# A change to a kernel

A Trainium2 kernel in raw Bass. Each change is traced through the code before it is run; then its result is given, and at the end why.

## The inputs

From the reference program:

~~~python
kernel_name = 'mk_metaformer_d1_conv_nhwc256_r2_977fab'
~~~

The reference program's inputs, by name, type and shape:

~~~text
x: float32 [4, 32, 32, 128]
L0_conv_w_offset: float32 [3, 3, 128, 27]
L0_conv_b_offset: float32 [27]
L0_conv_filt: float32 [128, 128, 3, 3]
L0_ffn_gate_w: float32 [128, 8]
L0_ffn_gate_b: float32 [8]
L0_ffn_W1: float32 [8, 128, 256]
L0_ffn_b1: float32 [8, 256]
L0_ffn_W2: float32 [8, 256, 128]
L0_ffn_b2: float32 [8, 128]
~~~

## The kernel

This version passes the check below. Parts that the changes do not touch are left out, as marked.

~~~python
from contextlib import ExitStack
import concourse.bass as bass
from concourse import mybir
F32 = mybir.dt.float32
BF16 = mybir.dt.bfloat16
I32 = mybir.dt.int32
U32 = mybir.dt.uint32
ALU = mybir.AluOpType
ACT = mybir.ActivationFunctionType
AX_X = mybir.AxisListType.X
P = 128
IMAGES, SIDE = 4, 32
C = 128
TAPS = 9
OFFS = 3 * TAPS
TILE = 4
TILES = SIDE // TILE
BANDS = IMAGES * SIDE // TILE
BPI = BANDS // IMAGES
REACH = 2
HALO = REACH + 1
WIN = TILE + 2 * HALO
Q = WIN * WIN
PADDED = SIDE + 2 * HALO
BORDER_ROWS = PADDED - 1
HATS = 2 * WIN
PARTS = 3
SLOT = PARTS * HATS
# ... lines 29 to 32 left out
EXPERTS, HID = 8, 256
HALVES = HID // P
BLOCK = 256
SUBS = BLOCK // P
REGION = P * BANDS + BLOCK
BLOCKS = (2 * P * BANDS + EXPERTS * (BLOCK - 1)) // BLOCK
ROW = C + 1
# ... lines 40 to 46 stand in the diff
T_BLKROW = T_BLK + BLOCKS
T_COLS = T_BLKROW + BLOCKS
# ... lines 49 to 52 left out
def window_constants():
# ... lines 54 to 60 left out
    rel = np.zeros((P, TAPS, 2, WIN), np.float32)
    rel[:, :, 0, :] = (dy[:, None] + ky[None, :] + HALO)[:, :, None] - j
    rel[:, :, 1, :] = (dx[:, None] + kx[None, :] + HALO)[:, :, None] - j
    spread = np.zeros((2, PARTS, 2, WIN, 2, 2, Q), np.float32)
    q = np.arange(Q)
    for odd in range(2):
        for part in range(PARTS):
            spread[odd, part, 0, q // WIN, odd, 0, q] = 1
            spread[odd, part, 1, q % WIN, odd, 1, q] = 1
    spread = spread.reshape(2 * SLOT, 4 * Q)
# ... lines 71 to 78 left out
    table = np.concatenate([
        e, e * REGION, np.arange(P * BANDS // BLOCK) * BLOCK, np.tril(np.ones((EXPERTS, EXPERTS))).ravel(),
        np.arange(BLOCKS), np.arange(BLOCKS) * BLOCK]).astype(np.float32)
    token = np.arange(BANDS)[None, :, None] * P + p[:, None, None]
    dest = (token + np.arange(2) * (P * BANDS)).astype(np.int32)
    padding = np.zeros((P, SUBS, ROW), np.int32)
    padding[:, :, C] = 2 * P * BANDS + np.arange(SUBS) * P + p[:, None]
    return {
        "rel": rel.reshape(P, TAPS * HATS),
        "spread": spread,
# ... lines 89 to 91 left out
        "before": np.triu(np.ones((P, P), np.float32), 1),
        "table": np.broadcast_to(table, (P, T_COLS)).copy(),
        "dest": dest,
        "padding": padding,
    }
def program(nc, x_rows, x_tiles, w_offset, b_offset, filt, gate_w, gate_b, experts,
            rel, spread, fold, base, ident, before, table, dest, padding, out):
    with ExitStack() as ctx:
        def sb(name, shape, dt=F32):
            return ctx.enter_context(nc.sbuf_tensor(name, shape, dt))
        def sem(name):
            return ctx.enter_context(nc.semaphore(name))
        xpad = nc.dram_tensor("xpad", [IMAGES, PADDED, PADDED, C], F32, kind="Internal").ap()
        routed = nc.dram_tensor("routed", [EXPERTS * REGION + BLOCK, ROW], F32, kind="Internal").ap()
        result = nc.dram_tensor("result", [2 * P * BANDS + BLOCK, C], F32, kind="Internal").ap()
        rel_sb = sb("rel_sb", [P, TAPS * HATS])
        spread_f = sb("spread_f", [2 * SLOT, 4, Q])
        spread_sb = sb("spread_sb", [2 * SLOT, 4, Q], BF16)
        fold_sb = sb("fold_sb", [P, OFFS])
        ident_sb = sb("ident_sb", [P, P])
        identb_sb = sb("identb_sb", [P, P], BF16)
        before_f = sb("before_f", [P, P])
        before_sb = sb("before_sb", [P, P], BF16)
        every_sb = sb("every_sb", [P, P], BF16)
        table_sb = sb("table_sb", [P, T_COLS])
        dest_sb = sb("dest_sb", [P, BANDS, 2], I32)
        padding_sb = sb("padding_sb", [P, SUBS, ROW], I32)
        woff_sb = sb("woff_sb", [C, TAPS, 32])
        boff_sb = sb("boff_sb", [P, OFFS])
        filt_sb = sb("filt_sb", [C, TAPS, C])
        gw_sb = sb("gw_sb", [C, EXPERTS])
        gb_sb = sb("gb_sb", [P, EXPERTS])
        w_all = sb("w_all", [P, EXPERTS, WROW])
# ... lines 125 to 130 stand in the diff
        x1 = sb("x1", [P, BANDS, C])
        xnT = sb("xnT", [C, 2, SIDE + 2, SIDE + 2])
# ... lines 133 to 141 left out
        near_n = sb("near_n", [P, IMAGES])
# ... lines 143 to 150 left out
        S = sb("S", [Q, 2, TAPS * P])
        xwin = sb("xwin", [Q, 2, TILES, C])
# ... lines 153 to 171 left out
        corner = wide[:, :].rearrange("p (q k c) -> p q k c", q=4, k=TAPS)
# ... lines 173 to 182 left out
        slot = sb("slot", [P, 2, 2], U32)
        payload = sb("payload", [P, 2, 2, ROW])
        e_all = sb("e_all", [P, BANDS, EXPERTS])
        e_sum = sb("e_sum", [P, BANDS])
        share = sb("share", [P, 2, BANDS])
        count = sb("count", [1, EXPERTS])
        over_t = sb("over_t", [1, EXPERTS, P * BANDS // BLOCK])
# ... lines 190 to 194 left out
        blk_e = sb("blk_e", [1, BLOCKS])
        blk_first = sb("blk_first", [1, BLOCKS])
        blk_row = sb("blk_row", [1, BLOCKS])
        blk_i = sb("blk_i", [1, BLOCKS, 2], I32)
        pad_row = sb("pad_row", [1, EXPERTS], I32)
        w_blk = sb("w_blk", [P, RING, W_UP])
        rows_in = sb("rows_in", [P, RING, SUBS, ROW])
        to_a = sb("to_a", [P, RING, SUBS], I32)
        to_b = sb("to_b", [P, RING, SUBS], I32)
# ... lines 204 to 211 stand in the diff
        for name in (
            "settled tables_ready zeroed border_written x_in_0 x_in_1 x_in_2 x_in_3 x1_loaded experts_loaded early_loaded consts_loaded "
            "stats8 std8 rstd8 xn_ready xn_stored_first xn_stored_rest xnT_psum xnT_ready conv_psum conv_ready fold_psum "
            "offs_ready mask_ready near_ready near_psum far_ready dve_stat8 dve_hat dve_stat dve_rstd dve_slow "
            "pool_step dist_ready hat_ready hi_ready hat3_ready hatT_psum hatT_ready y_psum x_psum y_ready S_ready "
# ... lines 217 to 225 stand in the diff
        block = ctx.enter_context(nc.Block())
        def image_view(bank_ap):
# ... lines 228 to 231 left out
        def settle(eng):
            eng.sem_inc(s.settled, 1)
# ... lines 234 to 237 left out
        def block_loop(eng, step):
            for place in range(RING):
                step(0, place)
            with eng.Fori(1, TURNS - 1) as turn:
# ... lines 242 to 249 left out
        def is_last(turn, place):
            return isinstance(turn, int) and turn * RING + place == BLOCKS - 1
# ... lines 252 to 262 stand in the diff
        def at_least(eng, semaphore, value):
            if not isinstance(value, int) or value > 0:
# ... lines 265 to 270 stand in the diff
            sp.wait_ge(s.zeroed, 1)
            flat = xpad.rearrange("m r w c -> (m r w c)")
            row, edge = PADDED * C, HALO * C
            rest = HALO * row - edge
            for m in range(IMAGES):
                first = m * PADDED * row + HALO * row - edge
                sp.dma_start(flat[first:first + (SIDE + 1) * row].rearrange("(r n) -> r n", n=row)[:, 0:2 * edge],
                             zero[0:SIDE + 1, :]).then_inc(s.border_written, 16)
            for m in range(IMAGES + 1):
                lo = max(m * PADDED * row - rest, 0)
                hi = min(m * PADDED * row + rest, IMAGES * PADDED * row)
                sp.dma_start(flat[lo:hi].rearrange("(r n) -> r n", r=BORDER_ROWS), zero[:, 0:(hi - lo) // BORDER_ROWS]
                             ).then_inc(s.border_written, 16)
            for m in range(IMAGES):
                sp.wait_ge(s.xn_ready, m + 1)
                rows = xpad[m, HALO:HALO + SIDE, HALO:HALO + SIDE, :].rearrange("(b r) w c -> r w b c", r=TILE)
# ... lines 287 to 292 stand in the diff
                at_least(sp, s.samp_psum, 3 * (b - 1))
                for t in range(TILES):
                    sp.dma_start(xwin[:, par, t, :], xpad[image, bass.ds(row, WIN), TILE * t:TILE * t + WIN, :]
                                 ).then_inc((s.win_even, s.win_odd)[par], 16)
# ... lines 297 to 299 left out
            sp.wait_ge(s.xn_stored_rest, 16 * TILE * (IMAGES - 1))
            sp.wait_ge(s.consts_loaded, 16 * N_CONSTS)
            sp.dma_start(routed[EXPERTS * REGION:, :].rearrange("(j p) w -> p j w", p=P),
                         padding_sb[:, :, :].bitcast(F32)).then_inc(s.idle_written, 16)
            def load_experts(e):
                sp.dma_start(w_all[:, bass.ds(e, 2), :], experts[:, bass.ds(e, 2), :]).then_inc(s.experts_loaded, 16)
            load_experts(0)
            flag = is_far(sp)
            with sp.If(flag):
                with sp.Fori(0, BANDS) as b:
                    sp.wait_ge(s.base_free, b + 1)
                    sp.dma_start(base_sb[:, :], base[b]).then_inc(s.base_loaded, 16)
                with sp.Fori(1, IMAGES) as m:
                    load_experts(m * 2)
            with sp.Else():
                for b in range(2, BPI):
                    load_windows(b, b % 2, 0, TILE * b)
                with sp.Fori(1, IMAGES) as m:
# ... lines 318 to 328 stand in the diff
                at_least(sp, s.rowsT_psum, i - 2)
                at_least(sp, s.to_ready, i - 2)
# ... lines 331 to 339 stand in the diff
                for place in range(RING):
                    load_rows(turn, place)
            for slot in range(RING):
# ... lines 343 to 364 stand in the diff
            nc.gpsimd.memset(woff_sb[:, :, :], 0.0).then_inc(s.zeroed, 1)
            nc.gpsimd.memset(xnT[:, :, :, :], 0.0).then_inc(s.zeroed, 1)
            nc.gpsimd.memset(eps_c[:, :], LN_C_EPS).then_inc(s.zeroed, 1)
            nc.gpsimd.memset(eps_t[:, :], LN_T_EPS).then_inc(s.zeroed, 1)
            nc.gpsimd.memset(ones[:, :], 1.0).then_inc(s.zeroed, 1)
            nc.gpsimd.memset(mask[:, :, :, :], 1.0).then_inc(s.zeroed, 1)
# ... lines 371 to 376 stand in the diff
            nc.gpsimd.tensor_copy(before_sb[:, :], before_f[:, :]).then_inc(s.tables_ready, 1)
            def distances(b, par):
                o = offs[:, b, 0:2 * TAPS].rearrange("p (yx k one) -> p k yx one", yx=2, one=1)
                d = dist[:, par, :].rearrange("p (k yx j) -> p k yx j", k=TAPS, yx=2)
                r = rel_sb[:, :].rearrange("p (k yx j) -> p k yx j", k=TAPS, yx=2)
                nc.gpsimd.tensor_tensor(d, o.broadcast_to([P, TAPS, 2, WIN]), r, ALU.add
# ... lines 383 to 392 left out
            def pack(b, par):
                pool.wait_ge(s.xn2_ready, b + 1)
                settle(pool)
                at_least(pool, (s.scat_even, s.scat_odd)[par], (b // 2) * 32 if isinstance(b, int) else (b - par) * 16)
                if not isinstance(b, int):
                    settle(pool)
                nc.gpsimd.tensor_copy(payload[:, par, :, 0:C], xn2[:, par, :].unsqueeze(1).broadcast_to([P, 2, C])
                                      ).then_inc(s.payload_ready, 1)
                nc.gpsimd.tensor_copy(payload[:, par, :, C:C + 1].bitcast(I32), dest_sb[:, b, :].unsqueeze(2)
                                      ).then_inc(s.payload_ready, 1)
            def scatter(b, par):
# ... lines 404 to 407 left out
                for c2 in range(2):
                    nc.gpsimd.indirect_dma_start(
                        routed, bass.IndirectOffsetOnAxis(slot[:, par, c2:c2 + 1], 0), payload[:, par, c2, :], None
# ... lines 411 to 416 left out
            pool.wait_ge(s.offs_ready, IMAGES)
            flag = is_far(pool)
            with pool.If(flag):
                def gather(b, par):
                    pool.wait_ge(s.idx_ready, b + 1)
                    settle(pool)
                    for c4 in range(4):
                        for k in range(TAPS):
                            nc.gpsimd.indirect_dma_start(
                                corner[:, c4, k, :], None, xpad.rearrange("m r w c -> (m r w) c"),
                                bass.IndirectOffsetOnAxis(idx[:, c4, k:k + 1], 0)).then_inc(s.gathered, 16)
# ... lines 428 to 431 left out
                with pool.Fori(1, BANDS // 2) as i:
                    gather(i * 2, 0)
                    gather(i * 2 + 1, 1)
            with pool.Else():
# ... lines 436 to 448 left out
                with pool.Fori(0, PAIRS_OF_BANDS) as i:
# ... lines 450 to 453 left out
                scatter(BANDS - 3, 1)
                pack(BANDS - 2, 0)
# ... lines 456 to 461 stand in the diff
                settle(pool)
                for j in range(SUBS):
                    nc.gpsimd.indirect_dma_start(
                        result, bass.IndirectOffsetOnAxis(to_b[:, slot, j:j + 1].bitcast(U32), 0), y[:, slot, j, :],
                        None, bounds_check=2 * P * BANDS - 1, oob_is_err=False
                    ).then_inc(sent[slot], 16)
            with pool.Fori(0, TURNS) as turn:
                for place in range(RING):
                    send(turn, place)
        @block.scalar
# ... lines 472 to 494 stand in the diff
                nc.scalar.activation(sd8[:, bands], mv8[:, bands, 1], ACT.Sqrt, bias=eps_c[:, :]).then_inc(s.std8, 1)
            def evacuate_xnT(m):
                at_least(act, s.conv_psum, (m - 1) * 2)
                for h in range(2):
                    act.wait_ge(s.xnT_psum, m * 2 + h + 1)
                    nc.scalar.activation(xnT[:, m % 2, 1 + 16 * h:17 + 16 * h, 1:1 + SIDE], image_view(bank[h][:, :]),
                                         ACT.Copy).then_inc(s.xnT_ready, 1)
            def evacuate_conv(m, h):
                at_least(act, s.fold_psum, m * 2 + h - 1)
                act.wait_ge(s.conv_psum, m * 2 + h + 1)
                for b in range(4):
                    nc.scalar.activation(
                        conv_sb[:, h, b * P:(b + 1) * P].rearrange("g (t dy dx) -> g t dy dx", t=TILES, dy=TILE),
                        bank[2 + h][:, b * P:(b + 1) * P].rearrange("g (dy t dx) -> g t dy dx", dy=TILE, t=TILES),
                        ACT.Copy).then_inc(s.conv_ready, 1)
# ... lines 510 to 513 left out
            act.wait_ge(s.zeroed, N_CLEARED)
            std_image(0)
# ... lines 516 to 526 stand in the diff
            def hi_part(b, par):
                act.wait_ge(s.hat_ready, b + 1)
                nc.scalar.activation(hat3[:, par, 0:TAPS, 0:HATS],
                                     hat[:, par, :].rearrange("p (k h) -> p k h", k=TAPS),
                                     ACT.Copy).then_inc(s.hi_ready, 1)
            def evacuate_hatT(b):
                act.wait_ge(s.hatT_psum, b + 1)
                nc.scalar.activation(hatT[:, :, :],
                                     bank4b[0:2 * SLOT, 0:PAIRS * P].rearrange("r (i t) -> r i t", i=PAIRS),
                                     ACT.Copy).then_inc(s.hatT_ready, 1)
            def copy_y(b, par, u):
                act.wait_ge(s.y_psum, b * 3 + u + 1)
                at_least(act, s.S_ready, b * 3 + u - 1)
                slot, n = (par + u) % 2, UNITS[u]
                nc.scalar.activation(ysp[:, slot, 0:n], bank[slot][0:Q, 0:n], ACT.Copy).then_inc(s.y_ready, 1)
            def sample_view(par, g):
                t0 = sum(GROUPS[:g])
                return samp[:, par, :, :].rearrange("c k (t p) -> c t k p", t=TILES)[:, t0:t0 + GROUPS[g]]
            def evacuate_samples(b, par, g):
                at_least(act, s.e_psum, b - 1)
                act.wait_ge(s.samp_psum, b * 3 + g + 1)
                nc.scalar.activation(
                    sample_view(par, g),
                    bank[5 + (par + g) % 2][:, 0:GROUPS[g] * TAPS * TT].rearrange(
                        "c (t k p) -> c t k p", k=TAPS, p=TT), ACT.Copy).then_inc(s.samp_act, 1)
# ... lines 552 to 555 left out
            def evacuate_tokens(b, par):
                act.wait_ge(s.t_psum, b + 1)
                nc.scalar.activation(xn2T[:, par, :], bank[4][:, 0:P], ACT.Copy).then_inc(s.xn2T_ready, 1)
# ... lines 559 to 561 left out
            for m in range(1, IMAGES):
                mask_image(m)
            flag = is_far(act)
            with act.If(flag):
                with act.Fori(0, BANDS // 2) as i:
                    for par in range(2):
                        b = i * 2 + par
                        for k in range(TAPS):
                            act.wait_ge(s.g_psum, b * TAPS + k + 1)
                            nc.scalar.activation(samp[:, par, k, :], bank[k % 2][:, 0:P], ACT.Copy
# ... lines 572 to 574 left out
            with act.Else():
# ... lines 576 to 592 left out
                with act.Fori(0, PAIRS_OF_BANDS) as i:
                    step(i * 2 + HEAD, 0)
                    step(i * 2 + HEAD + 1, 1)
                for b in range(TAIL, BANDS):
                    step(b, b % 2)
# ... lines 598 to 605 stand in the diff
                e = expert_of(act, i)
                at_least(act, s.h_ready, (i - 2) * HALVES)
                act.dma_start(w_blk[:, slot, :], w_all[:, e, 0:W_UP]).then_inc(w_arrived[slot], 16)
            def evacuate_rows(turn, place):
                i, slot, uses = block_at(turn, place)
                act.wait_ge(s.rowsT_psum, i + 1)
                at_least(act, s.h_psum, i - 2)
                nc.scalar.activation(rowsT[:, slot, :], bank[slot][:, 0:BLOCK], ACT.Copy).then_inc(s.rowsT_ready, 1)
            def gelu(turn, place):
                i, slot, uses = block_at(turn, place)
                act.wait_ge(s.h_psum, i + 1)
                at_least(act, s.y_psum2, i - 2)
                for h in range(HALVES):
                    nc.scalar.activation(hid[:, slot, h, :], bank[3 + slot][:, h * BLOCK:(h + 1) * BLOCK], ACT.Gelu,
# ... lines 620 to 625 left out
                    load_weights(turn + 1, place)
            act.wait_ge(s.experts_loaded, 16 * (EXPERTS // 2))
# ... lines 628 to 635 stand in the diff
                dve.wait_ge(x_arrived[m], 16)
                bands = range(m * BPI, (m + 1) * BPI)
# ... lines 638 to 643 left out
            def normalise_image(m):
# ... lines 645 to 648 left out
                for b in bands:
                    last = nc.vector.tensor_scalar(x_nat[:, b, :], x_nat[:, b, :], mv8[:, b, 0:1],
                                                   rs8[:, b:b + 1], ALU.subtract, ALU.mult)
                last.then_inc(s.xn_ready, 1)
            def offsets_image(m):
                dve.wait_ge(s.fold_psum, m * 2 + 2)
                bands = slice(m * BPI, (m + 1) * BPI)
                nc.vector.tensor_tensor(
                    offs[:, bands, :], bank[5][:, 0:BPI * OFFS].rearrange("p (b o) -> p b o", o=OFFS),
                    boff_sb[:, :].unsqueeze(1).broadcast_to([P, BPI, OFFS]), ALU.add).then_inc(s.offs_ready, 1)
# ... lines 659 to 662 left out
                nc.vector.tensor_tensor(within.rearrange("p (b o) -> p b o", b=BPI), o, o, ALU.mult
                                        ).then_inc(s.near_ready, 1)
                dve.wait_ge(s.near_ready, 3 * m + 1)
                nc.vector.tensor_scalar(within, within, float(REACH * REACH), None, ALU.is_le
                                        ).then_inc(s.near_ready, 1)
                dve.wait_ge(s.near_ready, 3 * m + 2)
                nc.vector.tensor_reduce(near_n[:, m:m + 1], within, AX_X, ALU.add).then_inc(s.near_ready, 1)
            def hats(b, par):
                dve.wait_ge(s.dist_ready, b + 1)
                nc.vector.scalar_tensor_tensor(tent[:, par, :], dist[:, par, :], -1.0, dist[:, par, :],
                                               ALU.mult, ALU.max).then_inc(s.dve_hat, 1)
                dve.wait_ge(s.dve_hat, b * 2 + 1)
                nc.vector.tensor_scalar(tent[:, par, :], tent[:, par, :], -1.0, 0.0, ALU.add, ALU.min
                                        ).then_inc(s.dve_hat, 1)
                dve.wait_ge(s.dve_hat, b * 2 + 2)
                nc.vector.tensor_tensor(
                    hat[:, par, :].rearrange("p (k j) -> p k j", j=WIN),
                    tent[:, par, :].rearrange("p (k j) -> p k j", j=WIN),
                    mask[:, b, :, :].rearrange("p k yx -> p (k yx)").unsqueeze(2).broadcast_to([P, 2 * TAPS, WIN]),
                    ALU.mult).then_inc(s.hat_ready, 1)
            def multiply(b, par, u):
                at_least(dve, s.samp_psum, (b - 1) * 3)
# ... lines 685 to 687 left out
                nc.vector.tensor_tensor(S[:, par, c0:c0 + n], ysp[:, slot, 0:n], bank[2 + slot][0:Q, 0:n],
                                        ALU.mult).then_inc(s.S_ready, 1)
            def samples(b, par):
                at_least(dve, s.e_psum, b - 1)
# ... lines 692 to 697 left out
            def residual(b, par):
                dve.wait_ge(s.e_psum, b + 1)
                nc.vector.tensor_tensor(x1[:, b, :], x1[:, b, :], bank[7][:, 0:C], ALU.add).then_inc(s.x1_ready, 1)
# ... lines 701 to 706 left out
            def normalise(b, par):
# ... lines 708 to 712 left out
                nc.vector.tensor_scalar(xn2[:, par, :], x1[:, b, :], mv1[:, par, 0:1], rs1[:, par:par + 1],
                                        ALU.subtract, ALU.mult).then_inc(s.xn2_ready, 1)
# ... lines 715 to 719 left out
            def choose(b, par):
# ... lines 721 to 728 left out
                nc.vector.tensor_tensor(
                    chosen[:, par, :, :], table_sb[:, T_RANK:T_RANK + EXPERTS].unsqueeze(1).broadcast_to([P, 2, EXPERTS]),
                    topi[:, par, 0:2].unsqueeze(2).broadcast_to([P, 2, EXPERTS]), ALU.is_equal).then_inc(s.route, 1)
# ... lines 732 to 738 left out
            def place_rows(b, par):
                dve.wait_ge(s.place_psum, b + 1)
                nc.vector.tensor_tensor(place[:, :], bank[7][:, 256:256 + EXPERTS],
                                        table_sb[:, T_REGION:T_REGION + EXPERTS], ALU.add).then_inc(s.place_ready, 1)
# ... lines 743 to 751 left out
                nc.vector.tensor_reduce(slot_f[:, :], placed[:, :, :], AX_X, ALU.add).then_inc(s.slot_f_ready, 1)
# ... lines 753 to 757 left out
            dve.wait_ge(s.early_loaded, 16 * 4)
# ... lines 759 to 768 left out
            dve.wait_ge(s.mask_ready, IMAGES)
            dve.wait_ge(s.consts_loaded, 16 * N_CONSTS)
            dve.wait_ge(s.x1_loaded, 16)
            flag = is_far(dve)
            with dve.If(flag):
                def gathered_band(b, par):
# ... lines 775 to 804 left out
                    for c4 in range(1, 4):
                        for k in range(TAPS):
                            link(nc.vector.scalar_tensor_tensor(gsum[:, k, :], corner[:, c4, k, :],
                                                                cw[:, c4, k:k + 1], gsum[:, k, :],
                                                                ALU.mult, ALU.add))
# ... lines 810 to 820 left out
                with dve.Fori(1, BANDS // 2) as i:
                    gathered_band(i * 2, 0)
                    gathered_band(i * 2 + 1, 1)
            with dve.Else():
# ... lines 825 to 844 left out
                with dve.Fori(0, PAIRS_OF_BANDS) as i:
# ... lines 846 to 858 left out
            def then(ins):
                ins.then_inc(s.plan_step, 1)
                m[0] += 1
                dve.wait_ge(s.plan_step, m[0])
            def row_of(first, n):
                return table_sb[0:1, first:first + n]
# ... lines 865 to 870 stand in the diff
            then(nc.vector.tensor_reduce(nblk[:, :], over_t[:, :, :], AX_X, ALU.add))
            then(nc.vector.tensor_tensor(tri_t[:, :, :], nblk[:, :].unsqueeze(1).broadcast_to([1, EXPERTS, EXPERTS]),
                                         row_of(T_TRI, EXPERTS * EXPERTS).rearrange("o (a b) -> o a b", a=EXPERTS),
                                         ALU.mult))
            then(nc.vector.tensor_reduce(upto[:, :], tri_t[:, :, :], AX_X, ALU.add))
            then(nc.vector.tensor_tensor(past[:, :, :], row_of(T_BLK, BLOCKS).unsqueeze(2).broadcast_to([1, BLOCKS, EXPERTS]),
                                         upto[:, :].unsqueeze(1).broadcast_to([1, BLOCKS, EXPERTS]), ALU.is_ge))
            then(nc.vector.tensor_reduce(blk_e[:, :], past[:, :, :], AX_X, ALU.add))
            then(nc.vector.tensor_tensor(past_n[:, :, :], past[:, :, :],
                                         nblk[:, :].unsqueeze(1).broadcast_to([1, BLOCKS, EXPERTS]), ALU.mult))
            then(nc.vector.tensor_reduce(blk_first[:, :], past_n[:, :, :], AX_X, ALU.add))
            then(nc.vector.scalar_tensor_tensor(blk_row[:, :], blk_first[:, :], -float(BLOCK), row_of(T_BLKROW, BLOCKS),
                                                ALU.mult, ALU.add))
# ... lines 884 to 891 stand in the diff
                                    top_all[:, :, 0:1].broadcast_to([P, BANDS, EXPERTS]), ALU.subtract
                                    ).then_inc(s.exp_in, 1)
            dve.wait_ge(s.exp_out, 1)
            nc.vector.tensor_reduce(e_sum[:, :], e_all[:, :, :], AX_X, ALU.add).then_inc(s.share_step, 1)
            dve.wait_ge(s.share_step, 1)
            nc.vector.reciprocal(share[:, 0, :], e_sum[:, :]).then_inc(s.share_step, 1)
            dve.wait_ge(s.share_step, 2)
            nc.vector.tensor_tensor(share[:, 1, :], e_all[:, :, 1], share[:, 0, :], ALU.mult).then_inc(s.share_step, 1)
            def keep_dest(turn, place):
                i, slot, uses = block_at(turn, place)
                dve.wait_ge(rows_arrived[slot], uses * 16 + 16)
                at_least(dve, s.y_done, i - 2)
# ... lines 904 to 907 left out
            def finish(turn, place):
                i, slot, uses = block_at(turn, place)
                e = expert_of(dve, i)
                dve.wait_ge(s.y_psum2, i + 1)
                at_least(dve, sent[slot], uses * (16 * SUBS))
                b2_row = w_all[:, e, WROW - C:].unsqueeze(1).broadcast_to([P, SUBS, C])
                nc.vector.tensor_tensor(y[:, slot, :, :], bank[slot][:, BLOCK:2 * BLOCK].rearrange(
                    "p (j c) -> p j c", c=C), b2_row, ALU.add).then_inc(s.y_ready2, 1)
# ... lines 916 to 922 left out
            dve.wait_ge(s.experts_loaded, 16 * (EXPERTS // 2))
            keep_dest(0, 0)
# ... lines 925 to 948 stand in the diff
            pe.wait_ge(s.zeroed, N_CLEARED)
            def transpose_image(m):
                pe.wait_ge(s.xn_ready, m + 1)
                at_least(pe, s.xnT_ready, m * 2)
# ... lines 953 to 957 left out
            def convolve(m, h):
                pe.wait_ge(s.xnT_ready, m * 2 + 2)
                at_least(pe, s.conv_ready, (m * 2 + h - 1) * 4)
# ... lines 961 to 967 left out
            def fold_groups(m, h):
                pe.wait_ge(s.conv_ready, (m * 2 + h + 1) * 4)
                if h == 0:
                    at_least(pe, s.offs_ready, m)
# ... lines 972 to 977 left out
            for m in range(IMAGES):
# ... lines 979 to 981 left out
                if m + 1 < IMAGES:
# ... lines 983 to 985 left out
            fold_groups(IMAGES - 1, 1)
            pe.wait_ge(s.near_ready, 3 * IMAGES)
            for m in range(IMAGES):
                last = nc.tensor.matmul(bank[6][0:1, 0:1], near_n[:, m:m + 1], ones[:, :],
                                        start=(m == 0), stop=(m == IMAGES - 1))
# ... lines 991 to 1000 left out
            def spread_hats(b, par, u):
# ... lines 1002 to 1004 left out
                at_least(pe, s.y_ready, b * 3 + u - 1)
                nc.tensor.matmul(bank[slot][0:Q, 0:n], spread_sb[:, 2 * odd, :], moving,
                                 start=True, stop=True).then_inc(s.y_psum, 1)
                at_least(pe, s.S_ready, b * 3 + u - 1)
# ... lines 1009 to 1011 left out
            def sample(b, par, loads, g):
                if g == 0:
                    pe.wait_ge(s.S_ready, b * 3 + 3)
                    pe.wait_ge((s.win_even, s.win_odd)[par], loads * (16 * TILES))
                    at_least(pe, s.samp_act, b * 2)
                elif g == 1:
                    at_least(pe, s.samp_dve, b)
                else:
                    pe.wait_ge(s.samp_act, b * 2 + 1)
                weights = S[:, par, :].rearrange("q (k t p) -> q t k p", k=TAPS, t=TILES)
# ... lines 1022 to 1027 left out
            def project(b, par, taps, order):
                if taps[0] == 0:
                    at_least(pe, s.x1_ready, b)
                    at_least(pe, s.place_ready, b - 1)
                for j in taps:
                    last = nc.tensor.matmul(bank[7][:, 0:C], samp[:, par, j, :], filt_sb[:, order[j], :],
# ... lines 1034 to 1042 left out
            def gate(b, par):
                pe.wait_ge(s.xn2T_ready, b + 1)
                nc.tensor.matmul(bank[4][:, 0:EXPERTS], xn2T[:, par, :], gw_sb[:, :],
# ... lines 1046 to 1052 left out
            pe.wait_ge(s.consts_loaded, 16 * N_CONSTS)
            pe.wait_ge(s.tables_ready, 3)
# ... lines 1055 to 1060 stand in the diff
                        pe.wait_ge(s.gsum_ready, b + 1)
                        for k in range(TAPS):
# ... lines 1063 to 1067 left out
                        for j in range(TAPS):
                            last = nc.tensor.matmul(bank[7][:, 0:C], samp[:, par, j, :], filt_sb[:, j, :],
# ... lines 1070 to 1074 left out
            with pe.Else():
# ... lines 1076 to 1099 left out
                with pe.Fori(0, PAIRS_OF_BANDS) as i:
# ... lines 1101 to 1116 left out
            nc.tensor.matmul(bank[6][:, 0:EXPERTS], every_sb[:, :], seen[:, 0, :], start=True, stop=True
                             ).then_inc(s.count_psum, 1)
            def transpose_rows(turn, place):
                i, slot, uses = block_at(turn, place)
                pe.wait_ge(rows_arrived[slot], uses * 16 + 16)
# ... lines 1122 to 1125 left out
            def up(turn, place):
                i, slot, uses = block_at(turn, place)
                pe.wait_ge(w_arrived[slot], uses * 16 + 16)
# ... lines 1129 to 1134 left out
            def down(turn, place):
                i, slot, uses = block_at(turn, place)
# ... lines 1137 to 1190 left out
~~~

## The check

Each version is built for the chip and then run in the instruction-level simulator with its race detector on. The run must end, and the outputs must be finite and agree with the reference within bounds. A version can fail by a data race, a semaphore race, a deadlock, NaN or inf, wrong values, a read of memory that it has not written, or a refusal by the build. The simulator fills memory that was never written with NaN and refuses most reads of bytes that still belong to an earlier tile. The race detector takes semaphore waits and drains, with what follows from them, as order. Queue order serves between TensorE's matmuls and transposes, except in the row-tile case below; on another engine it does not order a compute instruction's write after an earlier compute instruction's read, whatever the distance. It also counts as data races, when nothing orders them, two engines on one PSUM bank and 32-partition quadrant, reads included; two matmuls from different row tiles of one tiling mode into one bank and quadrant; and two Pool instructions in which different Q7 cores both read or both write the same 16 partitions, the cores being counted from each operand's start partition. A wait on an engine's compute instruction covers its earlier compute instructions. Most reads of SBUF or PSUM bytes last written under another tensor's name are refused, padding included.

## Change 1, to the kernel above

~~~diff
--- before.py
+++ after.py
@@ -40,7 +40,9 @@
 W_UP = HID + HALVES
 WROW = W_UP + HALVES * C + C
 RING = 3
+SP_PADS, POOL_PADS = 3, 2
 GB = 4
+BACK = 4
 T_RANK, T_REGION, T_THRESH = 0, EXPERTS, 2 * EXPERTS
 T_TRI = T_THRESH + P * BANDS // BLOCK
 T_BLK = T_TRI + EXPERTS * EXPERTS
@@ -125,6 +127,7 @@
         eps_c = sb("eps_c", [P, 1])
         eps_t = sb("eps_t", [P, 1])
         ones = sb("ones", [P, 1])
+        warm = sb("warm", [P, 1])
         zero = sb("zero", [BORDER_ROWS, 2 * HALO * C])
         wide = sb("wide", [P, 4 * TAPS * C])
         x_nat = wide[:, 0:BANDS * C].rearrange("p (b c) -> p b c", c=C)
@@ -204,8 +207,8 @@
         rowsT = sb("rowsT", [C, RING, BLOCK])
         hid = sb("hid", [P, RING, HALVES, BLOCK])
         y = sb("y", [P, RING, SUBS, C])
-        y_back = sb("y_back", [P, 2, 2, GB, C])
-        res = sb("res", [P, 2, GB, C])
+        y_back = wide[:, 0:BACK * 2 * GB * C].rearrange("p (r c2 b c) -> p r c2 b c", r=BACK, c2=2, b=GB)
+        res = sb("res", [P, BACK, GB, C])
         bank = [ctx.enter_context(nc.psum_tensor(f"bank{n}", [P, 512], F32)) for n in range(8)]
         bank4b = bank[4][:, :].bitcast(BF16)
         S_ = {}
@@ -217,9 +220,9 @@
             "win_even win_odd samp_psum samp_act samp_dve e_psum x1_ready std1_ready mean1_ready xn2_ready "
             "t_psum xn2T_ready l_psum base_free base_loaded idx_ready gathered gsum_ready g_psum samp_slow "
             "route stashed place_psum place_ready placed_ready slot_f_ready slot_ready payload_ready scat_even scat_odd "
-            "exp_in exp_out share_step count_psum plan_step plan_ready idle_written pads_written "
+            "exp_in exp_out warmed share_step count_psum plan_step pad_ready plan_ready idle_written pads_written pads_by_pool "
             "w_in_0 w_in_1 w_in_2 rows_in_0 rows_in_1 rows_in_2 rowsT_psum rowsT_ready h_psum h_ready y_psum2 y_ready2 to_ready y_done "
-            "back_even back_odd sent_0 sent_1 sent_2 res_step stored_even stored_odd"
+            "back_0 back_1 back_2 back_3 sent_0 sent_1 sent_2 scaled res_step res_ready stored_0 stored_1 stored_2 stored_3"
         ).split():
             S_[name] = sem(name)
         s = type("Sems", (), S_)
@@ -252,11 +255,19 @@
         w_arrived = (s.w_in_0, s.w_in_1, s.w_in_2)
         rows_arrived = (s.rows_in_0, s.rows_in_1, s.rows_in_2)
         sent = (s.sent_0, s.sent_1, s.sent_2)
+        back_arrived = (s.back_0, s.back_1, s.back_2, s.back_3)
+        stored = (s.stored_0, s.stored_1, s.stored_2, s.stored_3)
         def expert_of(eng, i):
             return eng.value_load(blk_i[0:1, i, 1:2], min_val=0, max_val=EXPERTS - 1)
         x_arrived = (s.x_in_0, s.x_in_1, s.x_in_2, s.x_in_3)
         def image_rows(m):
             return x_nat[:, m * BPI:(m + 1) * BPI, :]
+        def rows_of(ap, n):
+            return ap.rearrange("(one o) -> one o", one=1).broadcast_to([P, n])
+        def write_padding(eng, e, written):
+            row = eng.value_load(pad_row[0:1, e:e + 1], min_val=e * REGION, max_val=e * REGION + P * BANDS)
+            eng.dma_start(routed[bass.ds(row, BLOCK), :].rearrange("(j p) w -> p j w", p=P),
+                          padding_sb[:, :, :].bitcast(F32)).then_inc(written, 16)
         def is_far(eng):
             eng.wait_ge(s.far_ready, 1)
             return eng.value_load(far[0:1, 0:1], min_val=0, max_val=1)
@@ -265,6 +276,18 @@
                 eng.wait_ge(semaphore, value)
         @block.sync
         def _(sp):
+            def load(dst, src):
+                sp.dma_start(dst, src).then_inc(s.consts_loaded, 16)
+            def load_consts():
+                load(rel_sb[:, :], rel)
+                load(spread_f[:, :, :], spread.rearrange("r (f q) -> r f q", f=4))
+                load(before_f[:, :], before)
+                load(table_sb[:, :], table)
+                load(dest_sb[:, :, :], dest)
+                load(padding_sb[:, :, :], padding)
+                load(filt_sb[:, :, :], filt)
+                load(gw_sb[:, :], gate_w)
+                load(gb_sb[:, :], rows_of(gate_b, EXPERTS))
             for m in range(IMAGES):
                 sp.dma_start(image_rows(m), x_rows[m * BPI:(m + 1) * BPI].rearrange("b p c -> p b c")
                              ).then_inc(x_arrived[m], 16)
@@ -287,6 +310,8 @@
                 for r in range(TILE):
                     sp.dma_start(rows[r], image_rows(m)[SIDE * r:SIDE * (r + 1)]
                                  ).then_inc(s.xn_stored_first if m == 0 else s.xn_stored_rest, 16)
+                if m == 0:
+                    load_consts()
             sp.wait_ge(s.border_written, 16 * (2 * IMAGES + 1))
             sp.wait_ge(s.xn_stored_first, 16 * TILE)
             def load_windows(b, par, image, row):
@@ -318,11 +343,9 @@
                     load_experts(m * 2)
                     for r in range(BPI):
                         load_windows(m * BPI + r, r % 2, m, TILE * r)
-            sp.wait_ge(s.plan_ready, 1)
-            for e in range(EXPERTS):
-                row = sp.value_load(pad_row[0:1, e:e + 1], min_val=e * REGION, max_val=e * REGION + P * BANDS)
-                sp.dma_start(routed[bass.ds(row, BLOCK), :].rearrange("(j p) w -> p j w", p=P),
-                             padding_sb[:, :, :].bitcast(F32)).then_inc(s.pads_written, 16)
+            sp.wait_ge(s.pad_ready, 1)
+            for e in range(SP_PADS):
+                write_padding(sp, e, s.pads_written)
             def load_rows(turn, place):
                 i, slot, uses = block_at(turn, place)
                 row = sp.value_load(blk_i[0:1, i, 0:1], min_val=0, max_val=EXPERTS * REGION)
@@ -331,9 +354,11 @@
                 sp.dma_start(rows_in[:, slot, :, :], routed[bass.ds(row, BLOCK), :].rearrange("(j p) w -> p j w", p=P)
                              ).then_inc(rows_arrived[slot], 16)
             sp.wait_ge(s.idle_written, 16)
-            sp.wait_ge(s.pads_written, 16 * EXPERTS)
+            sp.wait_ge(s.pads_written, 16 * (EXPERTS - POOL_PADS))
+            sp.wait_ge(s.pads_by_pool, 16 * POOL_PADS)
             sp.wait_ge(s.scat_even, 32 * (BANDS // 2))
             sp.wait_ge(s.scat_odd, 32 * (BANDS // 2))
+            sp.wait_ge(s.plan_ready, 1)
             for place in range(RING):
                 load_rows(0, place)
             with sp.Fori(1, TURNS) as turn:
@@ -343,22 +368,18 @@
                 sp.wait_ge(sent[slot], 16 * SUBS * TURNS)
             back = result[0:2 * P * BANDS, :].rearrange("(c g b p) d -> c g p b d", c=2, b=GB, p=P)
             out_v = out.rearrange("(g b) p c -> g p b c", b=GB)
-            def load_back(g, par):
+            def load_back(g):
                 for c2 in range(2):
-                    sp.dma_start(y_back[:, par, c2, :, :], back[c2, g]).then_inc((s.back_even, s.back_odd)[par], 16)
-            def store_out(g, par):
-                sp.wait_ge(s.res_step, (g + 1) * (2 * GB))
-                sp.dma_start(out_v[g], res[:, par, :, :]).then_inc((s.stored_even, s.stored_odd)[par], 16)
-            load_back(0, 0)
-            load_back(1, 1)
-            with sp.Fori(0, BANDS // GB // 2 - 1) as i:
-                for par in range(2):
-                    store_out(i * 2 + par, par)
-                    load_back(i * 2 + par + 2, par)
-            for par in range(2):
-                store_out(BANDS // GB - 2 + par, par)
-            sp.wait_ge(s.stored_even, 16 * (BANDS // GB // 2))
-            sp.wait_ge(s.stored_odd, 16 * (BANDS // GB // 2))
+                    sp.dma_start(y_back[:, g % BACK, c2], back[c2, g]).then_inc(back_arrived[g % BACK], 16)
+            for g in range(BACK):
+                load_back(g)
+            for g in range(BANDS // GB):
+                sp.wait_ge(s.res_ready, g + 1)
+                sp.dma_start(out_v[g], res[:, g % BACK, :, :]).then_inc(stored[g % BACK], 16)
+                if g + BACK < BANDS // GB:
+                    load_back(g + BACK)
+            for slot in range(BACK):
+                sp.wait_ge(stored[slot], 16 * (BANDS // GB // BACK))
         @block.gpsimd
         def _(pool):
             nc.gpsimd.memset(zero[:, :], 0.0).then_inc(s.zeroed, 1)
@@ -371,6 +392,7 @@
             nc.gpsimd.memset(hat3[:, :, TAPS, :], 0.0).then_inc(s.zeroed, 1)
             nc.gpsimd.memset(every_sb[:, :], 1.0).then_inc(s.zeroed, 1)
             nc.gpsimd.memset(seen[:, 0, :], 0.0).then_inc(s.zeroed, 1)
+            pool.wait_ge(s.early_loaded, 16 * 4)
             pool.wait_ge(s.consts_loaded, 16 * N_CONSTS)
             nc.gpsimd.tensor_copy(spread_sb[:, :, :], spread_f[:, :, :]).then_inc(s.tables_ready, 1)
             nc.gpsimd.tensor_copy(identb_sb[:, :], ident_sb[:, :]).then_inc(s.tables_ready, 1)
@@ -456,6 +478,9 @@
                 scatter(BANDS - 2, 0)
                 pack(BANDS - 1, 1)
                 scatter(BANDS - 1, 1)
+            pool.wait_ge(s.pad_ready, 1)
+            for e in range(EXPERTS - POOL_PADS, EXPERTS):
+                write_padding(pool, e, s.pads_by_pool)
             def send(turn, place):
                 i, slot, uses = block_at(turn, place)
                 pool.wait_ge(s.y_done, i + 1)
@@ -472,23 +497,12 @@
         def _(act):
             def load(dst, src, loaded):
                 act.dma_start(dst, src).then_inc(loaded, 16)
-            def rows_of(ap, n):
-                return ap.rearrange("(one o) -> one o", one=1).broadcast_to([P, n])
-            early, late = s.early_loaded, s.consts_loaded
+            early = s.early_loaded
             load(ident_sb[:, :], ident, early)
             act.wait_ge(s.zeroed, 2)
             load(woff_sb[:, :, 0:OFFS], w_offset.rearrange("a b c o -> c (a b) o"), early)
             load(boff_sb[:, :], rows_of(b_offset, OFFS), early)
             load(fold_sb[:, :], fold, early)
-            load(rel_sb[:, :], rel, late)
-            load(spread_f[:, :, :], spread.rearrange("r (f q) -> r f q", f=4), late)
-            load(before_f[:, :], before, late)
-            load(table_sb[:, :], table, late)
-            load(dest_sb[:, :, :], dest, late)
-            load(padding_sb[:, :, :], padding, late)
-            load(filt_sb[:, :, :], filt, late)
-            load(gw_sb[:, :], gate_w, late)
-            load(gb_sb[:, :], rows_of(gate_b, EXPERTS), late)
             def std_image(m):
                 act.wait_ge(s.stats8, m * BPI + BPI)
                 bands = slice(m * BPI, (m + 1) * BPI)
@@ -516,11 +530,11 @@
             evacuate_xnT(0)
             std_image(1)
             for m in range(IMAGES):
+                if m + 2 < IMAGES:
+                    std_image(m + 2)
                 evacuate_conv(m, 0)
                 if m + 1 < IMAGES:
                     evacuate_xnT(m + 1)
-                if m + 2 < IMAGES:
-                    std_image(m + 2)
                 evacuate_conv(m, 1)
                 if m == IMAGES - 2:
                     mask_image(0)
@@ -598,8 +612,9 @@
                 evacuate_tokens(BANDS - 2, 0)
                 std_band(BANDS - 1, 1)
                 evacuate_tokens(BANDS - 1, 1)
-            act.wait_ge(s.exp_in, 1)
-            nc.scalar.activation(e_all[:, :, :], e_all[:, :, :], ACT.Exp).then_inc(s.exp_out, 1)
+            act.wait_ge(s.pad_ready, 1)
+            for e in range(SP_PADS, EXPERTS - POOL_PADS):
+                write_padding(act, e, s.pads_written)
             def load_weights(turn, place):
                 i, slot, uses = block_at(turn, place)
                 at_least(act, s.h_psum, i - 2)
@@ -628,8 +643,18 @@
             act.wait_ge(s.plan_ready, 1)
             for place in range(RING):
                 load_weights(0, place)
+            act.wait_ge(s.exp_in, 1)
+            nc.scalar.activation(e_all[:, :, :], e_all[:, :, :], ACT.Exp).then_inc(s.exp_out, 1)
+            nc.scalar.activation(warm[:, :], ones[:, :], ACT.Gelu).then_inc(s.warmed, 1)
             evacuate_rows(0, 0)
             block_loop(act, block_step)
+            act.wait_ge(s.share_step, 3)
+            for g in range(BANDS // GB):
+                act.wait_ge(back_arrived[g % BACK], 32 * (g // BACK + 1))
+                for j in range(GB):
+                    second = y_back[:, g % BACK, 1, j, :]
+                    nc.scalar.activation(second, second, ACT.Copy, scale=share[:, 1, g * GB + j:g * GB + j + 1]
+                                         ).then_inc(s.scaled, 1)
         @block.vector
         def _(dve):
             def stats_image(m):
@@ -865,6 +890,8 @@
             n_thr = P * BANDS // BLOCK
             dve.wait_ge(s.count_psum, 1)
             then(nc.vector.tensor_copy(count[:, :], bank[6][0:1, 0:EXPERTS]))
+            nc.vector.tensor_tensor(pad_row[:, :], count[:, :], row_of(T_REGION, EXPERTS), ALU.add
+                                    ).then_inc(s.pad_ready, 1)
             then(nc.vector.tensor_tensor(over_t[:, :, :], count[:, :].unsqueeze(2).broadcast_to([1, EXPERTS, n_thr]),
                                          row_of(T_THRESH, n_thr).unsqueeze(1).broadcast_to([1, EXPERTS, n_thr]),
                                          ALU.is_gt))
@@ -884,8 +911,7 @@
             then(nc.vector.scalar_tensor_tensor(blk_row[:, :], blk_e[:, :], float(REGION), blk_row[:, :],
                                                 ALU.mult, ALU.add))
             then(nc.vector.tensor_scalar(blk_i[:, :, 0], blk_row[:, :], float(EXPERTS * REGION), None, ALU.min))
-            then(nc.vector.tensor_scalar(blk_i[:, :, 1], blk_e[:, :], float(EXPERTS - 1), None, ALU.min))
-            nc.vector.tensor_tensor(pad_row[:, :], count[:, :], row_of(T_REGION, EXPERTS), ALU.add
+            nc.vector.tensor_scalar(blk_i[:, :, 1], blk_e[:, :], float(EXPERTS - 1), None, ALU.min
                                     ).then_inc(s.plan_ready, 1)
             dve.wait_ge(s.stashed, BANDS)
             nc.vector.tensor_tensor(e_all[:, :, :], top_all[:, :, :],
@@ -925,24 +951,18 @@
             block_loop(dve, block_step)
             finish(TURNS - 1, RING - 1)
             dve.wait_ge(s.share_step, 3)
-            def combine(g, par, first):
-                dve.wait_ge((s.back_even, s.back_odd)[par], g * 16 + (32 - 16 * par))
-                if not first:
-                    dve.wait_ge((s.stored_even, s.stored_odd)[par], g * 8 - 8 * par)
+            for g in range(BANDS // GB):
+                group_slot, uses = g % BACK, g // BACK
+                dve.wait_ge(back_arrived[group_slot], 32 * (uses + 1))
+                at_least(dve, stored[group_slot], 16 * uses)
                 for j in range(GB):
                     b = g * GB + j
-                    nc.vector.scalar_tensor_tensor(res[:, par, j, :], y_back[:, par, 0, j, :], share[:, 0, bass.ds(b, 1)],
+                    nc.vector.scalar_tensor_tensor(res[:, group_slot, j, :], y_back[:, group_slot, 0, j, :], share[:, 0, b:b + 1],
                                                    x1[:, b, :], ALU.mult, ALU.add).then_inc(s.res_step, 1)
-                dve.wait_ge(s.res_step, g * (2 * GB) + GB)
-                for j in range(GB):
-                    b = g * GB + j
-                    nc.vector.scalar_tensor_tensor(res[:, par, j, :], y_back[:, par, 1, j, :], share[:, 1, bass.ds(b, 1)],
-                                                   res[:, par, j, :], ALU.mult, ALU.add).then_inc(s.res_step, 1)
-            combine(0, 0, True)
-            combine(1, 1, True)
-            with dve.Fori(1, BANDS // GB // 2) as i:
-                combine(i * 2, 0, False)
-                combine(i * 2 + 1, 1, False)
+                dve.wait_ge(s.res_step, g * GB + GB)
+                dve.wait_ge(s.scaled, g * GB + GB)
+                nc.vector.tensor_tensor(res[:, group_slot, :, :], res[:, group_slot, :, :], y_back[:, group_slot, 1, :, :], ALU.add
+                                        ).then_inc(s.res_ready, 1)
         @block.tensor
         def _(pe):
             pe.wait_ge(s.early_loaded, 16 * 4)
@@ -1055,6 +1075,8 @@
             transpose_hats(0, 0)
             flag = is_far(pe)
             with pe.If(flag):
+                pe.wait_ge(s.win_even, 16 * TILES)
+                pe.wait_ge(s.win_odd, 16 * TILES)
                 with pe.Fori(0, BANDS // 2) as i:
                     for par in range(2):
                         b = i * 2 + par
~~~

### Trace

1. Hunks in order.
 - Constants SP_PADS=3, POOL_PADS=2, BACK=4.
 - New buffer `warm`; `y_back` becomes a view of `wide`; `res` goes from 2 to 4 slots.
 - Semaphores `warmed`, `pad_ready`, `pads_by_pool`, `scaled`, `res_ready`, `back_0..3`, `stored_0..3`.
 - Helpers `rows_of`, `write_padding`.
 - The nine late constant loads go from ACT to SP, after image 0's stores.
 - Padding writes are split over SP (0-2), ACT (3-5), Pool (6-7).
 - SP's final load/store loop is unrolled over 8 groups.
 - Pool waits `early_loaded`.
 - ACT: `std_image(m + 2)` moves earlier; Exp moves behind the first weight loads; a warm Gelu is added; the tail scales `y_back`.
 - DVE: `pad_row` is computed earlier, `plan_ready` sits on the last `blk_i` write, and the combine is new.
 - PE's far branch waits for both windows.

2. Sizes. BANDS = 4*32/4 = 32. `wide` holds 4*9*128 = 4608 floats per partition; `y_back` takes 4*2*4*128 = 4096, so it fits. The old `y_back` frees 8192 bytes, `res` grows by 4096 and `warm` is tiny, so space shrinks. The printed semaphore names number under the 256 on the core, of which some are reserved.

3. Constants on SP. The nine loads are rel, spread, before, table, dest, padding, filt, gw, gb, the same nine as before, so `16 * N_CONSTS` keeps its meaning. Can they come too late? SP issues them after `xn_ready >= 1`, which needs x loads, stats and `std_image(0)`. ACT waits `zeroed`, whose printed memsets precede Pool's consts wait. The DVE image work runs before `dve.wait_ge(s.consts_loaded, ...)`, and PE's early matmuls use woff, fold and ident, all under `early_loaded`. No cycle. Pool's copy from `ident_sb` is covered by its new wait of 64.

4. ACT order. `std_image(m+2)` now precedes `evacuate_conv(m, 0)` and `evacuate_xnT(m+1)`. Does `stats_image(m+2)` on DVE need either? The DVE order, lines 753 to 757 and 759 to 768, is left out. The printed DVE waits of this phase are `x_arrived[m]` and, in `offsets_image(m)`, `fold_psum >= 2m+2`. The latter needs `evacuate_conv(m, 1)`, which followed `std_image(m+2)` in the old order too; if offsets(m) preceded stats(m+2), the passing version would hang. offsets(m-1) needs fold(m-1, 1), fed by `evacuate_conv(m-1, 1)`, still earlier on ACT. PE's convolve(m, 0) and (m, 1) need `xnT_ready` 2m+2 and at most 8m of `conv_ready`, both given earlier. No printed wait closes a cycle.

5. Padding rows. `pad_row` reads `count` after `then` has waited, and its increment is on the writing instruction. All three readers wait `pad_ready >= 1` before `value_load`. ACT's read of `padding_sb` is ordered because DVE passed `consts_loaded` before producing `pad_ready`; SP and Pool waited themselves. Experts are 0,1,2 / 3,4,5 / 6,7. Expert e writes e*REGION+count[e] for 256 rows, at most to (e+1)*REGION, while the scatter ends below e*REGION+count[e]; the ranges are disjoint. `pads_written` reaches 6*16 = 96 from SP and ACT, and SP waits for exactly 16*(8-2) = 96, the full total, so no subset meets it. `pads_by_pool` waits 32 of 32. The source bitcast to F32 matches `routed`, so no cast is asked of HWDGE.
 Could Pool hang on `pad_ready`? It follows `count_psum`, and Pool has issued every scatter before its wait. No cycle.

6. Plan. `plan_ready` is now on the write of `blk_i[:, :, 1]`; column 0 was finished by the preceding `then`. SP waits `plan_ready` before `load_rows`, and ACT before `load_weights`. DVE's own `expert_of` comes behind rows that SP loaded after that wait.

7. Exp moved. For places 0 to 2 of turn 0, `load_weights` needs no positive `h_psum` or `h_ready` (i-2 <= 0). DVE gives `exp_in` after `plan_ready` and `stashed`, then waits `exp_out`; ACT gets there without needing block work. `warm` reads `ones`, covered by `act.wait_ge(s.zeroed, N_CLEARED)`, and nobody reads `warm`.

8. `y_back` over `wide`. Who still uses these bytes when SP loads group 0? The xpad stores were waited through `xn_stored_first` 64 and `xn_stored_rest` 192. PE transposes, DVE statistics and the far-branch `corner` accesses all precede block work. SP first waits `sent[slot]` in full; Pool's send waits `y_done`, and the blocks pass through ACT, PE and DVE in order, so earlier accesses are covered. Name and tensor remain `wide`, and each group is wholly loaded before reading. Views in lines 153 to 171 are left out, but printed later code uses no other view of `wide`.

9. Tail, g=0: both loads give `back_0` = 32. DVE and ACT wait 32. DVE writes `res` slot 0 four times from half 0, `res_step` 4; ACT scales half 1 in place, `scaled` 4. DVE waits both at 4, then adds, `res_ready` 1. SP stores slot 0 and loads group 4 into slot 0. Is that load safe against ACT's writes? `res_ready` 1 follows `scaled` 4 and the DVE reads, so yes.
 g=4: waits `back_0` 64 and `stored_0` 16, so `res` slot 0 is no longer being read. `res_step` and `scaled` must reach 20, and they do.
 g=7: `back_3` 64, `stored_3` 16, counts 32, `res_ready` 8; no further load. Final `stored` per slot is 16*(8//4) = 32. A second load on a slot is issued only after both waiters passed its first, so partial increments cannot mix.

10. Operands and values. The scale is `share[:, 1, b:b+1]`, a [P, 1] SBUF operand, after `share_step` 3. The Trainium skill says ACTIVATE takes scale as a per-partition pointer; Copy gets its own operand handling there, with no bar on a pointer scale stated. The result is share0*y0 + x1 + share1*y1, as before. The final add has two SBUF inputs, both starting at partition 0.

11. PE far branch. Each window semaphore needs 64. The Else branch starts at b=2, so bands 0 and 1 are loaded before the branch; those calls sit in left-out lines 297 to 299. Their `at_least` values are not positive, so four DMAs of 16 meet each wait.

12. Weighing. No printed line yields a fault. The riskiest new access is SP's reload of a `y_back` slot that ACT rewrites in place; `sp.wait_ge(s.res_ready, g + 1)` behind `dve.wait_ge(s.scaled, g * GB + GB)` closes it. Remaining doubt is the hidden DVE image order and the pointer scale on Copy. The forecast is a pass.

Verdict before the run: it passes the check (chance of passing: 84 in 100).

### Result

The version passed the check.

## Why change 1 passed

A near version failed with a data race:

~~~text
RaceCondition: Single-core race (core 0)
READ(ident_sb) without proper synchronization with prior op WRITE(ident_sb) that updates early_loaded to 16, but this READ only waited on early_loaded >= 0. The prior op is SDMA packets on HWDGE queue of Activation (qActDynamicHW) engines 0,1,2,3,4,5,6,7,8,9,10,11,12,13,14,15 (#0 on engine 0).
Prior Instruction I-1711 : ACT DMACopy out=[dt.float32@ident_sb_set:[[128, 128], [1, 128]]] in=[dt.float32@in_ident_set:[[128, 128], [1, 128]]] queue=qActDynamicHW mode=Copy oob_is_err=True cce_op=AluOpType.bypass single_packet=False ant_dge_precooked=True  update:S[early_loaded]+=16
[cut]
~~~

From that version to this one (the hunks that bear on the fault; 7 others are left out):

~~~diff
--- before.py
+++ after.py
@@ -391,4 +393,5 @@
             nc.gpsimd.memset(every_sb[:, :], 1.0).then_inc(s.zeroed, 1)
             nc.gpsimd.memset(seen[:, 0, :], 0.0).then_inc(s.zeroed, 1)
+            pool.wait_ge(s.early_loaded, 16 * 4)
             pool.wait_ge(s.consts_loaded, 16 * N_CONSTS)
             nc.gpsimd.tensor_copy(spread_sb[:, :, :], spread_f[:, :, :]).then_inc(s.tables_ready, 1)
~~~

The easiest place to break is Pool's `nc.gpsimd.tensor_copy(identb_sb[:, :], ident_sb[:, :])`. ACT loads `ident_sb` under `early_loaded`, while the change moves the nine `consts_loaded` loads to SP. Pool's wait on `16 * N_CONSTS` therefore says nothing about ACT's ident load. SP's constants follow `xn_ready`, which needs ACT to have issued that load, but issue is not completion.

The line that keeps it right is `pool.wait_ge(s.early_loaded, 16 * 4)`. Four early loads add 16 each, so 64 is the full total. The near version lacks that line, and its message names the write of `ident_sb` (I-1711, on ACT's queue) and a read that waited on `early_loaded >= 0`. The reader is cut off; it is likely this Pool copy, since PE waits 64 before its own reads.

In the passing kernel before the change, ident and the nine constants were all issued by ACT. Waiting for the later loads' totals likely ordered ident there, by the skill page's rule that a semaphore increment lands after every earlier write of that SDMA engine.

The deciding rule is the message's: a read must be synchronised with the DMA that wrote the bytes, here by a wait on that DMA's semaphore. The skill page agrees that only the full count means the data landed.

On a chip. No chip run of this version is shown, and a pass in the simulator leaves that open.

The trace in hindsight. The forecast was right. Step 3 decided it: "covered by its new wait of 64". It did not say why moving the constants made that wait necessary.

Step 11 is false: "Each window semaphore needs 64" and "four DMAs of 16". TILES is 32 // 4 = 8, so each wait is 16 * 8 = 128, met by eight DMAs per band; its conclusion stands.

Step 4 is false in "The printed DVE waits of this phase are": DVE also waits `near_ready` at 3m+1 and 3m+2, its own increments.

Steps 4, 8 and 11 leaned on left-out lines. For the build and simulator, the pass settles the hidden image order and the pointer scale on Copy.

To carry over. When loads move from one issuing engine to another, check each reader of the loads that stayed behind: a wait on the moved loads' semaphore may no longer cover them, so where nothing else orders the reader after them, it needs the full count of the remaining loads' own semaphore.
